# Halving the DRAM token-sum buffers of the second layer's expert stage: scatter, overflow loop and final summation

A Trainium2 kernel in raw Bass, reviewed for correctness before it was run.

## The reference

~~~python
import numpy as np
import jax
import jax.numpy as jnp
def _softmax(x, axis=-1):
    return jax.nn.softmax(x, axis=axis)
def _gelu(x):
    return jax.nn.gelu(x, approximate=True)
def _silu(x):
    return jax.nn.silu(x)
def _sigmoid(x):
    return jax.nn.sigmoid(x)
def _layernorm(x, axis=-1, eps=1e-05):
    m = jnp.mean(x, axis=axis, keepdims=True)
    v = jnp.var(x, axis=axis, keepdims=True)
    return (x - m) / jnp.sqrt(v + eps)
def _scatter_add(tgt, idx, src, axis=0):
    return tgt.at[idx].add(src)
def _segment_sum(src, seg, n):
    return jax.ops.segment_sum(src, seg, n)
kernel_name = 'mk_flamingo_gated_d2_seqx_r8_fec106'
def setup_inputs(seed: int=0):
    np.random.seed(seed)
    _w = jnp.asarray
    def _rec_inputs():
        import jax
        import jax.numpy as jnp
        _rk = jax.random.key(seed)
        x = 0.5 + 0.2887 * jax.random.normal(jax.random.fold_in(_rk, 1), (4, 256, 256), jnp.float32)
        _lenS = 256 - jax.random.randint(jax.random.fold_in(_rk, 7), (4,), 0, max(1, 256 // 4) + 1, jnp.int32)
        _lenS2 = 256 - jax.random.randint(jax.random.fold_in(_rk, 8), (4,), 0, max(1, 256 // 4) + 1, jnp.int32)
        _ctx_512P = jax.random.normal(jax.random.fold_in(_rk, 11), (4, 16, 64), jnp.float32)
        _ctx_512c = jax.random.dirichlet(jax.random.fold_in(_rk, 511), 0.3 * jnp.ones((16,), jnp.float32), (4, 256))
        _ctx_512t = jnp.einsum('bsk,bkd->bsd', _ctx_512c, _ctx_512P)
        _ctx_512t = _ctx_512t * jax.lax.rsqrt(jnp.mean(jnp.square(_ctx_512t)) + 1e-12) * 0.953939
        ctx_512 = -0.000392918 + 0.999932 * (_ctx_512t + 0.3 * jax.random.normal(jax.random.fold_in(_rk, 611), (4, 256, 64), jnp.float32))
        _validS = jnp.arange(256)[None, :] < _lenS[:, None]
        _validS2 = jnp.arange(256)[None, :] < _lenS2[:, None]
        _causal = jnp.tril(jnp.ones((256, 256), dtype=bool))
        mask_SxS2_bk1 = jnp.broadcast_to(_validS2[0:1, :], (256, 256))
        mask_BxS2_bf0 = jnp.logical_not(jnp.ones((4, 256), dtype=bool))
        _g = jax.random.normal(jax.random.fold_in(_rk, 9001), (2, 2), jnp.float32)
        _g = jnp.sign(_g) * jnp.maximum(jnp.abs(_g), 1.0) + (_g == 0) * 1.0
        g_xattn = _g[0]
        g_ffn = _g[1]
        return (x, ctx_512, mask_SxS2_bk1, mask_BxS2_bf0, g_xattn, g_ffn)
    x, ctx_512, mask_SxS2_bk1, mask_BxS2_bf0, g_xattn, g_ffn = _rec_inputs()
    def _L0_xattn_setup():
        import jax, jax.numpy as jnp
        import numpy as np
        B, N, D = (16, 256, 64)
        H = 4
        TOP_K_RATIO = 0.3
        key = jax.random.key(seed)
        k1, k2, k3, k4 = jax.random.split(key, 4)
        h = jax.random.normal(k1, (B, N, D), dtype=jnp.float32)
        adj_raw = jax.random.uniform(k2, (B, N, N), dtype=jnp.float32)
        lim = 1.0 / np.sqrt(D)
        Wq = jax.random.uniform(k3, (D, D), minval=-lim, maxval=lim, dtype=jnp.float32)
        Wk = jax.random.uniform(k4, (D, D), minval=-lim, maxval=lim, dtype=jnp.float32)
        gamma_raw = jnp.float32(-0.85)
        return {'h': h, 'adj_raw': adj_raw, 'Wq': Wq, 'Wk': Wk, 'gamma_raw': gamma_raw}
    _L0_xattn_all = _L0_xattn_setup()
    _L0_xattn_in = {k: v for k, v in _L0_xattn_all.items() if k in ('Wq', 'Wk', 'gamma_raw')}
    del _L0_xattn_all
    def _L0_ffn_setup():
        import jax, jax.numpy as jnp
        import numpy as np
        NUM_EXPERTS = 4
        key = jax.random.key(seed)
        k1, k2, k3 = jax.random.split(key, 3)
        B, N, H = (8, 256, 256)
        E = NUM_EXPERTS
        I = H * 4 // E
        x = jax.random.normal(k1, (B, N, H), dtype=jnp.float32)
        gate_up_proj = jax.random.normal(k2, (E, H, 2 * I), dtype=jnp.float32) * 0.02
        down_proj = jax.random.normal(k3, (E, I, H), dtype=jnp.float32) * 0.02
        return {'x': x, 'gate_up_proj': gate_up_proj, 'down_proj': down_proj}
    _L0_ffn_all = _L0_ffn_setup()
    _L0_ffn_in = {k: v for k, v in _L0_ffn_all.items() if k in ('gate_up_proj', 'down_proj')}
    del _L0_ffn_all
    def _L1_xattn_setup():
        import jax, jax.numpy as jnp
        import numpy as np
        B, S, H = (8, 256, 64)
        key = jax.random.key(seed)
        kq, kk, kqc, kwq, kwk = jax.random.split(key, 5)
        q = jax.random.normal(kq, (B, S, H), dtype=jnp.float32)
        k = jax.random.normal(kk, (B, S, H), dtype=jnp.float32)
        qc_score = jax.random.uniform(kqc, (B, S, S), dtype=jnp.float32)
        attn_mask = jnp.triu(jnp.ones((S, S), dtype=bool), k=1)
        key_padding_mask = jnp.zeros((B, S), dtype=bool)
        scale = 1.0 / np.sqrt(H)
        Wq = jax.random.normal(kwq, (H, H), dtype=jnp.float32) * scale
        Wk = jax.random.normal(kwk, (H, H), dtype=jnp.float32) * scale
        bq = jnp.zeros((H,), dtype=jnp.float32)
        bk = jnp.zeros((H,), dtype=jnp.float32)
        return {'q': q, 'k': k, 'attn_mask': attn_mask, 'key_padding_mask': key_padding_mask, 'qc_score': qc_score, 'Wq': Wq, 'bq': bq, 'Wk': Wk, 'bk': bk}
    _L1_xattn_all = _L1_xattn_setup()
    _L1_xattn_in = {k: v for k, v in _L1_xattn_all.items() if k in ('Wq', 'bq', 'Wk', 'bk')}
    del _L1_xattn_all
    def _L1_ffn_setup():
        import jax, jax.numpy as jnp
        import numpy as np
        NUM_EXPERTS = 64
        TOP_K = 8
        HIDDEN = 256
        INTER = 96
        key = jax.random.key(seed)
        k1, k2, k3, k4, k5 = jax.random.split(key, 5)
        hidden_states = jax.random.normal(k1, (4, 32, HIDDEN), dtype=jnp.float32)
        gate_w = jax.random.normal(k2, (HIDDEN, NUM_EXPERTS), dtype=jnp.float32) * 0.02
        w_gate = jax.random.normal(k3, (NUM_EXPERTS, HIDDEN, INTER), dtype=jnp.float32) * 0.02
        w_up = jax.random.normal(k4, (NUM_EXPERTS, HIDDEN, INTER), dtype=jnp.float32) * 0.02
        w_down = jax.random.normal(k5, (NUM_EXPERTS, INTER, HIDDEN), dtype=jnp.float32) * 0.02
        return {'hidden_states': hidden_states, 'gate_w': gate_w, 'w_gate': w_gate, 'w_up': w_up, 'w_down': w_down}
    _L1_ffn_all = _L1_ffn_setup()
    _L1_ffn_in = {k: v for k, v in _L1_ffn_all.items() if k in ('gate_w', 'w_gate', 'w_up', 'w_down')}
    del _L1_ffn_all
    return {'x': x, 'ctx_512': ctx_512, 'mask_SxS2_bk1': mask_SxS2_bk1, 'mask_BxS2_bf0': mask_BxS2_bf0, 'g_xattn': g_xattn, 'g_ffn': g_ffn, 'L0_xattn_Wq': _L0_xattn_in['Wq'], 'L0_xattn_Wk': _L0_xattn_in['Wk'], 'L0_xattn_gamma_raw': _L0_xattn_in['gamma_raw'], 'L0_ffn_gate_up_proj': _L0_ffn_in['gate_up_proj'], 'L0_ffn_down_proj': _L0_ffn_in['down_proj'], 'L1_xattn_Wq': _L1_xattn_in['Wq'], 'L1_xattn_bq': _L1_xattn_in['bq'], 'L1_xattn_Wk': _L1_xattn_in['Wk'], 'L1_xattn_bk': _L1_xattn_in['bk'], 'L1_ffn_gate_w': _L1_ffn_in['gate_w'], 'L1_ffn_w_gate': _L1_ffn_in['w_gate'], 'L1_ffn_w_up': _L1_ffn_in['w_up'], 'L1_ffn_w_down': _L1_ffn_in['w_down']}
def reference(x, ctx_512, mask_SxS2_bk1, mask_BxS2_bf0, g_xattn, g_ffn, L0_xattn_Wq, L0_xattn_Wk, L0_xattn_gamma_raw, L0_ffn_gate_up_proj, L0_ffn_down_proj, L1_xattn_Wq, L1_xattn_bq, L1_xattn_Wk, L1_xattn_bk, L1_ffn_gate_w, L1_ffn_w_gate, L1_ffn_w_up, L1_ffn_w_down):
    import jax
    import jax.numpy as jnp
    def _L0_xattn_ref(h, adj_raw, Wq, Wk, gamma_raw):
        import jax, jax.numpy as jnp
        import numpy as np
        B, N, D = (16, 256, 64)
        H = 4
        TOP_K_RATIO = 0.3
        b, n, dm = h.shape
        d = dm // H
        Q = (h @ Wq.T).reshape(b, n, H, d).transpose(0, 2, 1, 3)
        K = (h @ Wk.T).reshape(b, n, H, d).transpose(0, 2, 1, 3)
        sim = jnp.einsum('bhnd,bhmd->bnm', Q, K) / (jnp.sqrt(jnp.float32(d)) * H)
        k = max(1, int(n * TOP_K_RATIO))
        topk_vals = jax.lax.top_k(sim, k)[0]
        threshold = topk_vals[:, :, -1:]
        sparse_mask = (sim >= threshold).astype(sim.dtype)
        A_learned = jax.nn.sigmoid(sim) * sparse_mask
        A_learned = (A_learned + jnp.swapaxes(A_learned, -1, -2)) * 0.5
        gamma = jax.nn.sigmoid(gamma_raw)
        return (1.0 - gamma) * adj_raw + gamma * A_learned
    def _L0_ffn_ref(x, gate_up_proj, down_proj):
        import jax, jax.numpy as jnp
        import numpy as np
        NUM_EXPERTS = 4
        B, N, H = x.shape
        E, _, two_I = gate_up_proj.shape
        I = two_I // 2
        G = N // E
        x4 = x.reshape(B, G, E, H)
        gu = jnp.einsum('bgeh,ehd->bged', x4, gate_up_proj)
        gate, up = (gu[..., :I], gu[..., I:])
        inter = jax.nn.silu(gate) * up
        out = jnp.einsum('bgei,eih->bgeh', inter, down_proj)
        return out.reshape(B, N, H)
    def _L1_xattn_ref(q, k, attn_mask, key_padding_mask, qc_score, Wq, bq, Wk, bk):
        import jax, jax.numpy as jnp
        import numpy as np
        B, S, H = (8, 256, 64)
        qp = jnp.einsum('bsh,oh->bso', q, Wq) + bq
        kp = jnp.einsum('bth,oh->bto', k, Wk) + bk
        scaling = jnp.asarray(float(H) ** (-0.5), dtype=qp.dtype)
        scores = jnp.einsum('bsh,bth->bst', qp, kp) * scaling
        scores = scores * qc_score
        mask = attn_mask[None, :, :] | key_padding_mask[:, None, :]
        scores = jnp.where(mask, -jnp.inf, scores)
        return jax.nn.softmax(scores, axis=-1)
    def _L1_ffn_ref(hidden_states, gate_w, w_gate, w_up, w_down):
        import jax, jax.numpy as jnp
        import numpy as np
        NUM_EXPERTS = 64
        TOP_K = 8
        HIDDEN = 256
        INTER = 96
        orig_shape = hidden_states.shape
        x = hidden_states.reshape(-1, orig_shape[-1])
        T = x.shape[0]
        router_logits = x @ gate_w
        probs = jax.nn.softmax(router_logits.astype(jnp.float32), axis=-1)
        top_vals, top_idx = jax.lax.top_k(probs, TOP_K)
        top_vals = top_vals / jnp.sum(top_vals, axis=-1, keepdims=True)
        rw = jnp.zeros((T, NUM_EXPERTS), dtype=x.dtype)
        rw = rw.at[jnp.arange(T)[:, None], top_idx].set(top_vals)
        g = jnp.einsum('th,ehi->tei', x, w_gate)
        u = jnp.einsum('th,ehi->tei', x, w_up)
        h = jax.nn.silu(g) * u
        h = h * rw[:, :, None]
        out = jnp.einsum('tei,eih->th', h, w_down)
        return out.reshape(orig_shape)
    x = x + jnp.tanh(g_xattn[0]) * _L0_xattn_ref(ctx_512, _layernorm(x, axis=-1), L0_xattn_Wq, L0_xattn_Wk, L0_xattn_gamma_raw)
    x = x + jnp.tanh(g_ffn[0]) * _L0_ffn_ref(_layernorm(x, axis=-1), L0_ffn_gate_up_proj, L0_ffn_down_proj)
    x = x + jnp.tanh(g_xattn[1]) * _L1_xattn_ref(ctx_512, ctx_512, mask_SxS2_bk1, mask_BxS2_bf0, _layernorm(x, axis=-1), L1_xattn_Wq, L1_xattn_bq, L1_xattn_Wk, L1_xattn_bk)
    x = x + jnp.tanh(g_ffn[1]) * _L1_ffn_ref(_layernorm(x, axis=-1), L1_ffn_gate_w, L1_ffn_w_gate, L1_ffn_w_up, L1_ffn_w_down)
    return x
_drawn_inputs = setup_inputs
def setup_inputs(seed=0):
    import zlib
    import numpy as np
    out = dict(_drawn_inputs(seed))
    spreads = {'g_ffn': (-1.0, 0.6), 'L1_xattn_bq': (0.0, 0.8), 'L1_xattn_bk': (0.0, 0.8)}
    factors = {'L0_ffn_gate_up_proj': 4.312,
     'L0_ffn_down_proj': 4.308,
     'L1_xattn_Wq': 3.083,
     'L1_xattn_Wk': 3.114,
     'L1_ffn_gate_w': 8.0,
     'L1_ffn_w_gate': 8.0,
     'L1_ffn_w_up': 8.0,
     'L1_ffn_w_down': 8.0}
    for name, (base, spread) in spreads.items():
        noise = np.random.default_rng([zlib.crc32(name.encode()), seed]).standard_normal(out[name].shape)
        drawn = base * np.exp(spread * noise) if base else spread * noise
        out[name] = jnp.asarray(drawn.astype(out[name].dtype))
    for name, factor in factors.items():
        out[name] = (out[name] * factor).astype(out[name].dtype)
    return out
~~~

## The kernel before

This version passed the check below.

Parts that the change does not touch are left out, as marked.

~~~python
from contextlib import ExitStack
import concourse.bass as bass
from concourse import mybir
F32 = mybir.dt.float32
U8 = mybir.dt.uint8
BF16 = mybir.dt.bfloat16
F16 = mybir.dt.float16
I32 = mybir.dt.int32
U32 = mybir.dt.uint32
ALU = mybir.AluOpType
ACT = mybir.ActivationFunctionType
P = 128
EPS = 1e-5
TOP_K_RATIO = 0.3
HEADS0 = 4
TOP_K_EXPERTS = 8
MASKED = -1e35
FLOOR = -1e30
REMOVED = -3e38
N_BANKS = 8
BANK = 512
SLOTS = 96
SUBS = 2
CAP = SLOTS * SUBS
W_RING = 8
X_RING = 9
Y_RING = 4
T_RING = 8
def gated_layers_kernel(nc, x, ctx_in, mask_ss, mask_bs, g_xattn, g_ffn, wq0, wk0, gamma_raw, gate_up, down,
                        wq1, bq1, wk1, bk1, router_w, w_gate_up, w_down, out):
    B, S, D = x.shape
    C = ctx_in.shape[2]
    NT = B * S // P
    HB = S // P
    NE0, _, GU = gate_up.shape
    I0 = GU // 2
    KC = D // P
    IC = I0 // P
    T = B * S
    NE, I1, _ = w_down.shape
    HALF = T // 2
    TE = HALF // NE0
    TOPK = max(1, int(S * TOP_K_RATIO))
    ROUNDS = -(-TOPK // 8)
    SIM_SCALE = 1.0 / (float(C // HEADS0) ** 0.5 * HEADS0)
    SCORE_SCALE = float(C) ** -0.5
    x_f = x.rearrange("b s d -> (b s) d").rearrange("(t p) d -> p t d", p=P)
    out_f = out.rearrange("b s d -> (b s) d").rearrange("(t p) d -> p t d", p=P)
    ctx_f = ctx_in.rearrange("b s d -> (b s) d").rearrange("(t p) d -> p t d", p=P)
    ROW = D + 1 + NE
    UNITS = NE - 1
    LAST_W_LANDED = 32 * (UNITS // W_RING + 1)
    LAST_W, LAST_X, LAST_Y, LAST_T, LAST_TWO = UNITS % W_RING, UNITS % X_RING, UNITS % Y_RING, UNITS % T_RING, UNITS % 2
    MAX_OVER = P // 2
    CLEAR_P = P // 2
    rows_dram = nc.dram_tensor("expert_rows", [NE * T + CAP, ROW], F32, kind="Internal").ap()
    sums_dram = [nc.dram_tensor(f"token_sums{n}", [T + CAP, D], F32, kind="Internal").ap() for n in range(Y_RING)]
    with ExitStack() as stack:
        def sb(name, shape, dt=F32):
            return stack.enter_context(nc.sbuf_tensor(name, shape, dt))
        def sem(name):
            return stack.enter_context(nc.semaphore(name))
        ident = sb("ident", [P, P])
        xs = sb("xs", [P, NT, D])
        ctx_rows = sb("ctx_rows", [P, NT, C])
        ctx_t = sb("ctx_t", [C, T])
        w_rows = sb("w_rows", [C, 4, C])
        w_t = sb("w_t", [C, 4, C])
        bias1 = sb("bias1", [C, 2])
        proj_rows = sb("proj_t", [P, 4, T])
        proj_t = proj_rows[0:C]
        sim = sb("sim", [P, NT, S])
        work = sb("work", [P, NT, S])
        top8 = sb("top8", [P, NT, ROUNDS, 8])
        adj = sb("adj", [P, NT, S])
        scores = sb("scores", [P, NT, S])
        x3 = scores
        mask_s8 = sb("mask_s8", [P, HB, S], U8)
        mask_b8 = sb("mask_b8", [P, B, S], U8)
        pen_s = sb("pen_s", [P, HB, S])
# ... lines 81 to 139 left out
        over_void = sb("over_void", [P, SUBS, P])
        over_target = sb("over_target", [P, SUBS], U32)
        over_w = sb("over_w", [P, SUBS])
        spare_row = sb("spare_row", [P, SUBS])
# ... lines 144 to 147 left out
        cuts = [0, 3 * SUBS * ROW]
        for n in (2 * KC * CAP, 2 * CAP, 2 * CAP):
            cuts.append(cuts[-1] + n)
        x_homes = [(reuse, n) for n in range(3)]
        for home in (sim, work):
            x_homes += [(home[:].rearrange("p t s -> p (t s)"), n) for n in range(3)]
        x_slots = [home[:, n * SUBS * ROW:(n + 1) * SUBS * ROW].rearrange("p (i d) -> p i d", i=SUBS) for home, n in x_homes]
        target = sb("target", [P, T_RING, SUBS], U32)
        slot_w = sb("slot_w", [P, T_RING, SUBS])
        x_slots_t = reuse[:, cuts[1]:cuts[2]].rearrange("p (n k c) -> p n k c", n=2, k=KC)
        silu1 = reuse[0:I1, cuts[2]:cuts[3]].rearrange("p (n c) -> p n c", n=2)
        h1_t = reuse[0:I1, cuts[3]:cuts[4]].rearrange("p (n c) -> p n c", n=2)
        wgu = sb("wgu", [P, W_RING, KC, 2 * I1])
        wd = proj_rows[0:I1].rearrange("p w t -> p (w t)")[:, 0:W_RING * D].rearrange("p (n d) -> p n d", n=W_RING)
        y_slots = down_w[:].rearrange("p e i d -> p (e i d)").rearrange("p (n i d) -> p n i d", n=Y_RING, i=SUBS)
        sums = [t[:].rearrange("p t s -> p (t s)").rearrange("p (t d) -> p t d", d=D) for t in (sim, work, adj, base)]
        psum = stack.enter_context(nc.psum_tensor("psum", [P, N_BANKS, BANK], F32))
        ld = {n: sem("ld_" + n) for n in ("x", "ctx", "w", "bias", "gates", "ms", "mb", "gu", "down", "router")}
# ... lines 166 to 170 left out
        dve_step = sem("dve_step")
        pen_step, pen_ready = sem("pen_step"), sem("pen_ready")
        sig_ready, adj_ready = sem("sig_ready"), sem("adj_ready")
        base_ready = sem("base_ready")
        var_ready, rstd_ready, shift_ready = sem("var_ready"), sem("rstd_ready"), sem("shift_ready")
        top8_ready, rest_ready = sem("top8_ready"), sem("rest_ready")
        ab_ready = sem("ab_ready")
        xn_ready = sem("xn_ready")
        h0_ready = sem("h0_ready")
        ebias_ready, exp_ready, dead_ready = sem("ebias_ready"), sem("exp_ready"), sem("dead_ready")
        l_neg_ready, e_ready, rw_ready = sem("l_neg_ready"), sem("e_ready"), sem("rw_ready")
        consts_ready, rows_ready, rows_cleared = sem("consts_ready"), sem("rows_ready"), sem("rows_cleared")
        x3_ready, x_rows_ready = sem("x3_ready"), sem("x_rows_ready")
        chosen_ready, place_ready, over_diag_ready, over_ready = sem("chosen_ready"), sem("place_ready"), sem("over_diag_ready"), sem("over_ready")
        placed = [sem(f"placed{b}") for b in range(B)]
        x_landed = [sem(f"x_landed{n}") for n in range(X_RING)]
        w_landed = [sem(f"w_landed{n}") for n in range(W_RING)]
        scattered = [sem(f"scattered{n}") for n in range(Y_RING)]
        xt_filled, xt_copied, gu_filled = sem("xt_filled"), sem("xt_copied"), sem("gu_filled")
        silu1_ready, h_ready, y_filled, y_ready = sem("silu1_ready"), sem("h_ready"), sem("y_filled"), sem("y_ready")
        over_x, over_target_ready = sem("over_x"), sem("over_target_ready")
        over_begun = sem("over_begun")
        sums_cleared = sem("sums_cleared")
        sums_landed = [[sem(f"sums_landed{half}_{n}") for n in range(Y_RING)] for half in range(2)]
        tokens_summed = sem("tokens_summed")
        out_ready, stored = sem("out_ready"), sem("stored")
        fills = []
        def add_fill(name, engine):
            fills.append((name, engine))
            return len(fills) - 1
        F_CTX, F_PROJ, F_SIM, F_SCORE = {}, {}, {}, {}
        F_CTX[0] = add_fill("ctx", "act")
        F_W = add_fill("w", "dve")
        F_PROJ[0, 0], F_PROJ[1, 0] = add_fill("q0", "act"), add_fill("k0", "dve")
        F_SIM[0], F_SIM[1] = add_fill("sim", "dve"), add_fill("sim", "act")
        F_CTX[1] = add_fill("ctx", "act")
        F_PROJ[0, 1], F_PROJ[1, 1] = add_fill("q0", "act"), add_fill("k0", "act")
        F_SIM[2], F_SIM[3] = add_fill("sim", "act"), add_fill("sim", "act")
        for w in (2, 3):
            for half in range(2):
                F_PROJ[w, half] = add_fill("proj", "act")
        for b in range(B):
            F_SCORE[b] = add_fill("score", "act")
        F_ADJT, F_XNT, F_YT, F_XNT2, F_LOGIT = {}, {}, {}, {}, {}
        F_GATE, F_UP, F_DOWN = {}, {}, {}
        def add_gate_up_fills(q):
            F_GATE[q], F_UP[q] = add_fill("gate", "act"), add_fill("up", "act")
# ... lines 218 to 242 left out
        F_RANK = {}
# ... lines 244 to 250 left out
        F_COUNT = add_fill("count", "dve")
        F_OVER = add_fill("over", "dve")
# ... lines 253 to 256 left out
        def bank(i):
            return psum[:, i % N_BANKS, :]
        LAYERNORMS = ((0, None), (1, 0), (1, 1), (1, 2), (1, 3), (2, 0), (2, 1), (3, 0), (3, 1), (2, 2), (2, 3), (3, 2), (3, 3))
        def layernorm_count(n, b):
            return LAYERNORMS.index((n, b)) + 1
        def tiles_of(b):
            return range(0, NT) if b is None else range(b * HB, (b + 1) * HB)
        def span(b):
            return slice(tiles_of(b).start, tiles_of(b).stop)
# ... lines 266 to 269 left out
        def xn_bank_view(i, k, permuted):
            src = bank(i)[:, k * S:(k + 1) * S]
            return src.rearrange("p (g e) -> p e g", e=NE0) if permuted else src
        def need(eng, semaphore, n):
            if not (isinstance(n, int) and n <= 0):
                eng.wait_ge(semaphore, n)
# ... lines 276 to 278 left out
        def load_over_expert(eng, j):
            return eng.value_load(over_expert[0:1, bass.ds(j, 1)], min_val=0, max_val=NE - 1)
        SCATTERED = [16 * SUBS * len(range(n, UNITS, Y_RING)) for n in range(Y_RING)]
        block = stack.enter_context(nc.Block())
        @block.sync
        def _(sp):
            sp.dma_start(ctx_rows[:], ctx_f).then_inc(ld["ctx"], 16)
            for i, w in enumerate((wq0, wk0, wq1, wk1)):
                sp.dma_start(w_rows[:, i, :], w).then_inc(ld["w"], 16)
            sp.dma_start(bias1[:, 0:1], bq1.rearrange("(c a) -> c a", a=1)).then_inc(ld["bias"], 16)
            sp.dma_start(bias1[:, 1:2], bk1.rearrange("(c a) -> c a", a=1)).then_inc(ld["bias"], 16)
            sp.dma_start(xs[:], x_f).then_inc(ld["x"], 16)
            sp.dma_start(gates[:, 0:2], g_xattn.rearrange("(a n) -> a n", a=1).to_broadcast([P, 2])).then_inc(ld["gates"], 16)
            sp.dma_start(gates[:, 2:4], g_ffn.rearrange("(a n) -> a n", a=1).to_broadcast([P, 2])).then_inc(ld["gates"], 16)
            sp.dma_start(gates[:, 4:5], gamma_raw.to_broadcast([P, 1])).then_inc(ld["gates"], 16)
            sp.dma_start(mask_s8[:], mask_ss.rearrange("(h p) m -> p h m", p=P)).then_inc(ld["ms"], 16)
            sp.dma_start(mask_b8[:].rearrange("p b s -> p (b s)"), mask_bs.rearrange("(a b) s -> a (b s)", a=1).to_broadcast([P, B * S])).then_inc(ld["mb"], 16)
            for e in range(NE0):
                sp.dma_start(gu_w[:, e], gate_up[e].rearrange("(k p) n -> p k n", p=P)).then_inc(ld["gu"], 16)
            for e in range(NE0):
                sp.dma_start(down_w[:, e], down[e].rearrange("(k p) n -> p k n", p=P)).then_inc(ld["down"], 16)
            sp.dma_start(router[:], router_w.rearrange("(k p) n -> p k n", p=P)).then_inc(ld["router"], 16)
            sp.wait_ge(rows_ready, 3)
            by_expert = rows_dram[0:NE * T].rearrange("(e r) d -> e (r d)", e=NE)
            sp.dma_start(by_expert[:, 0:CAP * ROW].rearrange("e (p n) -> p e n", p=SLOTS),
                         empty_rows[0:SLOTS].rearrange("p (a i) d -> p a (i d)", a=1).to_broadcast([SLOTS, NE, SUBS * ROW])).then_inc(rows_cleared, 16)
            for n in range(Y_RING):
                sp.dma_start(sums_dram[n].rearrange("(r p) d -> p r d", p=CLEAR_P),
                             empty_rows[0:CLEAR_P, 0:1, 0:D].to_broadcast([CLEAR_P, (T + CAP) // CLEAR_P, D])).then_inc(sums_cleared, 16)
            def load_weights(e):
                n = e % W_RING
                need(sp, y_filled, e - W_RING + 1)
                sp.dma_start(wgu[:, n].rearrange("p k n -> p (k n)"), w_gate_up[(e + 1) % NE]).then_inc(w_landed[n], 16)
                sp.dma_start(wd[:, n], w_down[(e + 1) % NE]).then_inc(w_landed[n], 16)
            def load_rows(e):
                n = e % X_RING
                need(sp, xt_copied, e - X_RING + 1)
                sp.dma_start(x_slots[n][0:SLOTS].rearrange("p i d -> p (i d)"),
                             by_expert[e + 1, 0:CAP * ROW].rearrange("(p n) -> p n", p=SLOTS)).then_inc(x_landed[n], 16)
            emptied(sp, F_SCORE[B - 1])
            for e in range(W_RING):
                load_weights(e)
            total_over = load_over(sp)
            for b in range(B):
                sp.wait_ge(placed[b], 16 * HB * TOP_K_EXPERTS)
            for e in range(X_RING):
                load_rows(e)
            for e in range(UNITS):
                if e + W_RING <= UNITS:
                    load_weights(e + W_RING)
                if e + X_RING < UNITS:
                    load_rows(e + X_RING)
            with sp.Fori(0, total_over) as j:
                first = sp.value_load(over_first[0:1, bass.ds(j, 1)], min_val=0, max_val=NE * T)
                e = load_over_expert(sp, j + 1)
                sp.wait_ge(xt_copied, j + UNITS)
                sp.dma_start(x_slots[LAST_X][0:SLOTS].rearrange("p i d -> p (i d)"),
                             rows_dram[bass.ds(first, CAP)].rearrange("(p i) d -> p (i d)", p=SLOTS)).then_inc(over_x, 16)
                sp.wait_ge(y_filled, j + (UNITS + 1))
                sp.dma_start(wgu[:, LAST_W].rearrange("p k n -> p (k n)"), w_gate_up[bass.ds(e, 1)].rearrange("a p n -> p (a n)")).then_inc(w_landed[LAST_W], 16)
                sp.dma_start(wd[:, LAST_W], w_down[bass.ds(e, 1)].rearrange("a p n -> p (a n)")).then_inc(w_landed[LAST_W], 16)
            for n in range(Y_RING):
                if n == LAST_Y:
                    sp.wait_ge(scattered[n], total_over * (16 * SUBS) + SCATTERED[n])
                    sp.sem_inc(over_begun, 1)
                else:
                    sp.wait_ge(scattered[n], SCATTERED[n])
                for half in range(2):
                    tiles = slice(half * NT // 2, (half + 1) * NT // 2)
                    sp.dma_start(sums[n][:, tiles], sums_dram[n][0:T].rearrange("(t p) d -> p t d", p=P)[:, tiles]).then_inc(sums_landed[half][n], 16)
            for t in range(NT):
                sp.wait_ge(out_ready, t + 1)
                sp.dma_start(out_f[:, t], xs[:, t]).then_inc(stored, 16)
            sp.wait_ge(stored, 16 * NT)
            sp.wait_ge(w_landed[LAST_W], total_over * 32 + LAST_W_LANDED)
            sp.sem_inc(over_begun, 1)
        @block.gpsimd
        def _(pool):
            pool.memset(ident[:], 0.0).then_inc(ident_zero, 1)
            pool.wait_ge(ident_zero, 1)
            pool.affine_select(out=ident[:], in_=ident[:], compare_op=ALU.not_equal, fill=1.0, base=0,
                               pattern=[[-1, P]], channel_multiplier=1).then_inc(ident_ready, 1)
            pool.memset(empty_rows[:, :, 0:D], 0.0).then_inc(rows_ready, 1)
            pool.memset(empty_rows[:, :, D + 1:ROW], 0.0).then_inc(rows_ready, 1)
            pool.iota(empty_rows[:, :, D].bitcast(U32), [[1, SUBS]], base=T, channel_multiplier=SUBS).then_inc(rows_ready, 1)
            pool.memset(minus_half[:], -0.5).then_inc(pen_step, 1)
            pool.memset(zeros[:], 0.0).then_inc(consts_ready, 1)
            pool.memset(ones_b[:], 1.0).then_inc(consts_ready, 1)
            pool.memset(ones_f[:], 1.0).then_inc(consts_ready, 1)
            pool.iota(row_id[:], [[0, 1]], base=0, channel_multiplier=1, allow_small_or_imprecise_dtypes=True).then_inc(consts_ready, 1)
            pool.iota(slot_row[:], [[1, SUBS]], base=0, channel_multiplier=SUBS, allow_small_or_imprecise_dtypes=True).then_inc(consts_ready, 1)
            pool.iota(expert_id[:], [[1, NE]], base=0, channel_multiplier=0, allow_small_or_imprecise_dtypes=True).then_inc(consts_ready, 1)
            pool.iota(first_row[:], [[T, NE]], base=1, channel_multiplier=0, allow_small_or_imprecise_dtypes=True).then_inc(consts_ready, 1)
            pool.iota(spare_row[:], [[1, SUBS]], base=T, channel_multiplier=SUBS, allow_small_or_imprecise_dtypes=True).then_inc(consts_ready, 1)
# ... lines 373 to 413 left out
            def place_rows(b, picked_from, picked_to):
                for n in range(picked_from, picked_to):
                    h, k = n // TOP_K_EXPERTS, n % TOP_K_EXPERTS
                    t = b * HB + h
                    if n == 0:
                        pool.wait_ge(rows_cleared, 16)
                        pool.wait_ge(place_ready, b + 1)
                        pool.wait_ge(rw_ready, b + 1)
                        pool.wait_ge(x_rows_ready, HB * (b + 1))
                    pool.indirect_dma_start(rows_dram, bass.IndirectOffsetOnAxis(ap=place_at[:, t, k:k + 1], axis=0),
                                            x_rows[:, t, :], None).then_inc(placed[b], 16)
            PICKS = HB * TOP_K_EXPERTS
            place_rows(0, 0, 2)
            inverse_deviation(2, 2)
            place_rows(0, 2, 4)
            inverse_deviation(2, 3)
            place_rows(0, 4, 10)
            inverse_deviation(3, 2)
            place_rows(0, 10, 13)
            inverse_deviation(3, 3)
            place_rows(0, 13, PICKS)
            for b in range(1, B):
                place_rows(b, 0, PICKS)
            total_over = load_over(pool)
            pool.wait_ge(sums_cleared, 16 * Y_RING)
            def scatter(e):
                n = e % Y_RING
                pool.wait_ge(y_ready, e + 1)
                for i in range(SUBS):
                    pool.indirect_dma_start(sums_dram[n], bass.IndirectOffsetOnAxis(ap=target[0:SLOTS, e % T_RING, i:i + 1], axis=0),
                                            y_slots[0:SLOTS, n, i, :], None, bounds_check=T + CAP - 1, oob_is_err=True, compute_op=ALU.add).then_inc(scattered[n], 16)
            for e in range(UNITS):
                scatter(e)
            with pool.Fori(0, total_over) as j:
                pool.wait_ge(y_ready, j + (UNITS + 1))
                pool.wait_ge(over_target_ready, j + 1)
                pool.sem_inc(over_begun, 1)
                for i in range(SUBS):
                    pool.indirect_dma_start(sums_dram[LAST_Y], bass.IndirectOffsetOnAxis(ap=over_target[0:SLOTS, i:i + 1], axis=0),
                                            y_slots[0:SLOTS, LAST_Y, i, :], None, bounds_check=T + CAP - 1, oob_is_err=True, compute_op=ALU.add).then_inc(scattered[LAST_Y], 16)
        @block.tensor
        def _(pe):
            def begin(i):
                if i >= N_BANKS:
                    emptied(pe, i - N_BANKS)
            pe.wait_ge(ident_ready, 1)
            def transpose_ctx(half):
                begin(F_CTX[half])
                for t in range(NT // 2):
                    last = pe.transpose(bank(F_CTX[half])[0:C, t * P:(t + 1) * P], ctx_rows[:, half * (NT // 2) + t, :], ident[:])
                last.then_inc(bank_filled, 1)
            def project(w, half):
                i = F_PROJ[w, half]
                begin(i)
                pe.matmul(bank(i)[0:C, :], w_t[:, w, :], ctx_t[:, half * HALF:(half + 1) * HALF], start=True, stop=True).then_inc(bank_filled, 1)
            def query_times_key(layer, fill, b):
                begin(fill[b])
                for h in range(HB):
                    t = b * HB + h
                    last = pe.matmul(bank(fill[b])[:, h * S:(h + 1) * S], proj_t[:, 2 * layer, t * P:(t + 1) * P],
                                     proj_t[:, 2 * layer + 1, b * S:(b + 1) * S], start=True, stop=True)
                last.then_inc(bank_filled, 1)
# ... lines 476 to 479 left out
            for i in range(4):
                last = pe.transpose(bank(F_W)[0:C, i * C:(i + 1) * C], w_rows[:, i, :], ident[0:C, 0:C])
            last.then_inc(bank_filled, 1)
            emptied(pe, F_W)
# ... lines 484 to 501 left out
            def transpose_adj(b):
# ... lines 503 to 505 left out
                for h in range(HB):
                    for m in range(HB):
                        last = pe.transpose(bank(i)[:, h * S + m * P:h * S + (m + 1) * P],
                                            adj[:, b * HB + m, h * P:(h + 1) * P], ident[:])
                last.then_inc(bank_filled, 1)
            def transpose_normed(fill, rows, ready, b):
# ... lines 512 to 514 left out
                for k in range(KC):
                    for h in range(HB):
                        last = pe.transpose(bank(i)[:, k * S + h * P:k * S + (h + 1) * P],
                                            rows[:, b * HB + h, k * P:(k + 1) * P], ident[:])
                last.then_inc(bank_filled, 1)
            def expert_down0(q):
# ... lines 521 to 538 left out
            def transpose_y0(b):
# ... lines 540 to 542 left out
                for h in range(HB):
                    for k in range(KC):
                        t = b * HB + h
                        last = pe.transpose(bank(i)[:, h * D + k * P:h * D + (k + 1) * P],
                                            y0_t[:, k, t * P:(t + 1) * P], ident[:])
                last.then_inc(bank_filled, 1)
            def router_logits(b):
# ... lines 550 to 620 left out
            emptied(pe, F_LOGIT[B - 1])
            total_over = load_over(pe)
            def transpose_slots(e):
                n = e % X_RING
                pe.wait_ge(x_landed[n], 16 * (e // X_RING + 1))
                need(pe, xt_copied, e - 1)
                for i in range(SUBS):
                    for k in range(KC):
                        last = pe.transpose(psum[:, e % 2, k * CAP + i * SLOTS:k * CAP + (i + 1) * SLOTS],
                                            x_slots[n][0:SLOTS, i, k * P:(k + 1) * P], ident[0:SLOTS, 0:SLOTS])
                last.then_inc(xt_filled, 1)
            def gate_up1(e):
                n = e % W_RING
                pe.wait_ge(xt_copied, e + 1)
                pe.wait_ge(w_landed[n], 32 * (e // W_RING + 1))
                need(pe, h_ready, e - 1)
                for part in range(2):
                    for k in range(KC):
                        last = pe.matmul(psum[0:I1, 2 + e % 2, part * CAP:(part + 1) * CAP], wgu[:, n, k, part * I1:(part + 1) * I1],
                                         x_slots_t[:, e % 2, k, :], start=k == 0, stop=k == KC - 1)
                last.then_inc(gu_filled, 1)
            def down1(e):
                n = e % W_RING
                pe.wait_ge(h_ready, e + 1)
                need(pe, y_ready, e - 1)
                for i in range(SUBS):
                    last = pe.matmul(psum[0:SLOTS, 4 + e % 2, i * D:(i + 1) * D], h1_t[:, e % 2, i * SLOTS:(i + 1) * SLOTS], wd[:, n, :],
                                     start=True, stop=True)
                last.then_inc(y_filled, 1)
# ... lines 650 to 657 left out
            down1(UNITS - 1)
            with pe.Fori(0, total_over) as j:
                pe.wait_ge(over_x, j * 16 + 16)
                pe.wait_ge(xt_copied, j + UNITS)
                pe.sem_inc(over_begun, 1)
                for i in range(SUBS):
                    for k in range(KC):
                        last = pe.transpose(psum[:, LAST_TWO, k * CAP + i * SLOTS:k * CAP + (i + 1) * SLOTS],
                                            x_slots[LAST_X][0:SLOTS, i, k * P:(k + 1) * P], ident[0:SLOTS, 0:SLOTS])
                last.then_inc(xt_filled, 1)
                pe.wait_ge(xt_copied, j + (UNITS + 1))
                pe.wait_ge(w_landed[LAST_W], j * 32 + LAST_W_LANDED)
                pe.wait_ge(h_ready, j + UNITS)
                pe.sem_inc(over_begun, 1)
                for part in range(2):
                    for k in range(KC):
                        last = pe.matmul(psum[0:I1, 2 + LAST_TWO, part * CAP:(part + 1) * CAP], wgu[:, LAST_W, k, part * I1:(part + 1) * I1],
                                         x_slots_t[:, LAST_TWO, k, :], start=k == 0, stop=k == KC - 1)
                last.then_inc(gu_filled, 1)
                pe.wait_ge(h_ready, j + (UNITS + 1))
                pe.wait_ge(y_ready, j + UNITS)
                pe.sem_inc(over_begun, 1)
                for i in range(SUBS):
                    last = pe.matmul(psum[0:SLOTS, 4 + LAST_TWO, i * D:(i + 1) * D], h1_t[:, LAST_TWO, i * SLOTS:(i + 1) * SLOTS], wd[:, LAST_W, :],
                                     start=True, stop=True)
                last.then_inc(y_filled, 1)
            pe.wait_ge(y_ready, total_over + UNITS)
            pe.sem_inc(over_begun, 1)
            for half in range(2):
                for n in range(Y_RING):
                    pe.wait_ge(sums_landed[half][n], 16)
                for t in range(half * NT // 2, (half + 1) * NT // 2):
                    for n in range(Y_RING):
                        last = pe.matmul(psum[:, t, 0:D], ident[:], sums[n][:, t], start=n == 0, stop=n == Y_RING - 1)
                    last.then_inc(tokens_summed, 1)
        @block.scalar
        def _(act):
            def filled(i):
                act.wait_ge(bank_filled, i + 1)
            def copy_ctx(half):
                filled(F_CTX[half])
                act.copy(ctx_t[:, half * HALF:(half + 1) * HALF], bank(F_CTX[half])[0:C, :]).then_inc(evac["act"], 1)
            def copy_projection(w, half):
                i = F_PROJ[w, half]
                filled(i)
                dst = proj_t[:, w, half * HALF:(half + 1) * HALF]
                if w < 2:
                    act.copy(dst, bank(i)[0:C, :]).then_inc(evac["act"], 1)
                else:
                    act.activation(dst, bank(i)[0:C, :], ACT.Identity, bias=bias1[:, w - 2:w - 1]).then_inc(evac["act"], 1)
            def copy_scaled(dst, fill, b, scale):
                filled(fill[b])
                act.mul(dst[:, span(b)].rearrange("p h s -> p (h s)"), bank(fill[b]), scale).then_inc(evac["act"], 1)
            copy_ctx(0)
            copy_projection(0, 0)
            copy_scaled(sim, F_SIM, 1, SIM_SCALE)
            copy_ctx(1)
# ... lines 715 to 733 left out
            def normalise(n, b):
                act.wait_ge(shift_ready, layernorm_count(n, b))
                for t in tiles_of(b):
                    dst, ready = (x_rows[:, t, 0:D], x_rows_ready) if n == 3 else (xn[:, t], xn_ready)
                    act.activation(dst, xs[:, t], ACT.Identity, bias=shift[:, n, t:t + 1], scale=rstd[:, n, t:t + 1]).then_inc(ready, 1)
            def evacuate_xnt(fill, permuted, b):
# ... lines 740 to 820 left out
            act.preload_act_table(ACT.Silu)
            total_over = load_over(act)
            def silu_gate(e):
                act.wait_ge(gu_filled, e + 1)
                need(act, h_ready, e - 1)
                act.activation(silu1[:, e % 2], psum[0:I1, 2 + e % 2, 0:CAP], ACT.Silu).then_inc(silu1_ready, 1)
            def copy_y(e):
                n = e % Y_RING
                act.wait_ge(y_filled, e + 1)
                need(act, scattered[n], 16 * SUBS * (e // Y_RING))
                for i in range(SUBS):
                    last = act.activation(y_slots[0:SLOTS, n, i], psum[0:SLOTS, 4 + e % 2, i * D:(i + 1) * D], ACT.Copy,
                                          scale=slot_w[0:SLOTS, e % T_RING, i:i + 1])
                last.then_inc(y_ready, 1)
            for e in range(UNITS):
# ... lines 836 to 838 left out
            copy_y(UNITS - 1)
            with act.Fori(0, total_over) as j:
                act.wait_ge(gu_filled, j + (UNITS + 1))
                act.wait_ge(h_ready, j + UNITS)
                act.activation(silu1[:, LAST_TWO], psum[0:I1, 2 + LAST_TWO, 0:CAP], ACT.Silu).then_inc(silu1_ready, 1)
                act.wait_ge(y_filled, j + (UNITS + 1))
                act.wait_ge(scattered[LAST_Y], j * (16 * SUBS) + SCATTERED[LAST_Y])
                for i in range(SUBS):
                    last = act.activation(y_slots[0:SLOTS, LAST_Y, i], psum[0:SLOTS, 4 + LAST_TWO, i * D:(i + 1) * D], ACT.Copy,
                                          scale=over_w[0:SLOTS, i:i + 1])
                last.then_inc(y_ready, 1)
        @block.vector
        def _(dve):
# ... lines 852 to 875 left out
            def keep_top(b):
                emptied(dve, F_SIM[b])
                tiles = range(b * HB, (b + 1) * HB)
                for r in range(ROUNDS):
                    for t in tiles:
                        if r:
                            dve.wait_ge(rest_ready, t % HB + 1 + HB * ((ROUNDS - 1) * b + r - 1))
                        dve.max(top8[:, t, r], (work if r else sim)[:, t]).then_inc(top8_ready, 1)
                    if r < ROUNDS - 1:
                        for t in tiles:
                            dve.wait_ge(top8_ready, t % HB + 1 + HB * (ROUNDS * b + r))
                            dve.match_replace(work[:, t], top8[:, t, r], (work if r else sim)[:, t], REMOVED).then_inc(rest_ready, 1)
                dve.wait_ge(top8_ready, HB * ROUNDS * (b + 1))
                dve.wait_ge(sig_ready, b + 1)
# ... lines 890 to 929 left out
            def add_softmax(b):
# ... lines 931 to 941 left out
                link(last)
                dve.sem_inc(dead_ready, 1)
            def choose_experts(b):
                tiles, both = tiles_of(b), span(b)
# ... lines 946 to 1035 left out
            link(dve.tensor_tensor(over_of[:, 1:2], over_of[:, 1:2], over_of[:, 3:4], ALU.add))
            link(dve.tensor_scalar(over_of[:, 1:2], over_of[:, 1:2], float(CAP), None, ALU.mult))
            link(dve.scalar_tensor_tensor(out=list_scratch[:, 2], in0=expert_id[:], scalar=over_of[:, 0:1], in1=counts[:],
                                          op0=ALU.is_equal, op1=ALU.mult, accum_out=over_of[:, 2:3]))
            link(dve.tensor_tensor(over_of[:, 2:3], over_of[:, 2:3], over_of[:, 1:2], ALU.subtract))
            link(dve.scalar_tensor_tensor(out=over_of[:, 1:2], in0=over_of[:, 0:1], scalar=float(T), in1=over_of[:, 1:2], op0=ALU.mult, op1=ALU.add))
            for n in range(3):
                last = dve.tensor_scalar(over_diag[:, n], ident[:], over_of[:, n:n + 1], None, ALU.mult)
            last.then_inc(over_diag_ready, 1)
            filled(F_OVER)
# ... lines 1046 to 1050 left out
            emptied(dve, F_OVER)
            dve.sem_inc(over_ready, 1)
            total_over = load_over(dve)
            def copy_slots_t(e):
                dve.wait_ge(xt_filled, e + 1)
                need(dve, gu_filled, e - 1)
                need(dve, scattered[e % Y_RING], 16 * SUBS * ((e - T_RING) // Y_RING + 1))
                dve.tensor_copy(target[0:SLOTS, e % T_RING], x_slots[e % X_RING][0:SLOTS, :, D].bitcast(U32))
                dve.tensor_copy(slot_w[0:SLOTS, e % T_RING], x_slots[e % X_RING][0:SLOTS, :, D + e + 2])
                dve.tensor_copy(x_slots_t[:, e % 2].rearrange("p k n -> p (k n)"), psum[:, e % 2, 0:KC * CAP]).then_inc(xt_copied, 1)
            def up_times_silu1(e):
                dve.wait_ge(silu1_ready, e + 1)
                need(dve, y_filled, e - 1)
                dve.tensor_tensor(h1_t[:, e % 2], silu1[:, e % 2], psum[0:I1, 2 + e % 2, CAP:2 * CAP], ALU.mult).then_inc(h_ready, 1)
            copy_slots_t(0)
            copy_slots_t(1)
            for e in range(UNITS):
                up_times_silu1(e)
                if e + 2 < UNITS:
                    copy_slots_t(e + 2)
            with dve.Fori(0, total_over) as j:
                e = load_over_expert(dve, j)
                dve.wait_ge(over_x, j * 16 + 16)
                dve.wait_ge(scattered[LAST_Y], j * (16 * SUBS) + SCATTERED[LAST_Y])
                dve.tensor_copy(over_w[0:SLOTS], x_slots[LAST_X][0:SLOTS, :, bass.ds(e + D + 1, 1)].rearrange("p i a -> p (i a)"))
                for i in range(SUBS):
                    last = dve.scalar_tensor_tensor(out=over_target[0:SLOTS, i:i + 1], in0=x_slots[LAST_X][0:SLOTS, i, D:D + 1].bitcast(U32),
                                                    scalar=spare_row[0:SLOTS, i:i + 1], in1=over_void[0:SLOTS, i, bass.ds(j, 1)],
                                                    op0=ALU.min, op1=ALU.max)
                last.then_inc(over_target_ready, 1)
                dve.wait_ge(xt_filled, j + (UNITS + 1))
                dve.wait_ge(gu_filled, j + UNITS)
                dve.tensor_copy(x_slots_t[:, LAST_TWO].rearrange("p k n -> p (k n)"), psum[:, LAST_TWO, 0:KC * CAP]).then_inc(xt_copied, 1)
                dve.wait_ge(silu1_ready, j + (UNITS + 1))
                dve.wait_ge(y_filled, j + UNITS)
                dve.tensor_tensor(h1_t[:, LAST_TWO], silu1[:, LAST_TWO], psum[0:I1, 2 + LAST_TWO, CAP:2 * CAP], ALU.mult).then_inc(h_ready, 1)
            dve.wait_ge(x3_ready, NT)
            for t in range(NT):
                dve.wait_ge(tokens_summed, t + 1)
                dve.tensor_tensor(xs[:, t], psum[:, t, 0:D], x3[:, t], ALU.add).then_inc(out_ready, 1)
_INS = ["x", "ctx_512", "mask_SxS2_bk1", "mask_BxS2_bf0", "g_xattn", "g_ffn", "L0_xattn_Wq", "L0_xattn_Wk",
        "L0_xattn_gamma_raw", "L0_ffn_gate_up_proj", "L0_ffn_down_proj", "L1_xattn_Wq", "L1_xattn_bq", "L1_xattn_Wk",
        "L1_xattn_bk", "L1_ffn_gate_w"]
def kernel(**inputs):
# ... lines 1095 to 1100 left out
    for name in _INS:
# ... lines 1102 to 1105 left out
        args.append(nc.dram_tensor(f"in_{name}", a.shape, _mybir.dt.from_np(a.dtype), kind="ExternalInput").ap())
    gate_up = _np.concatenate([_np.asarray(inputs["L1_ffn_w_gate"]), _np.asarray(inputs["L1_ffn_w_up"])], axis=2)
    n_experts, d_model, d_both = gate_up.shape
    gate_up = gate_up.reshape(n_experts, d_model // P, P, d_both).transpose(0, 2, 1, 3).reshape(n_experts, P, -1)
    for name, a in (("L1_ffn_w_gate_up", gate_up), ("L1_ffn_w_down", inputs["L1_ffn_w_down"])):
        a = _np.ascontiguousarray(a)
        arrays[f"in_{name}"] = a
        args.append(nc.dram_tensor(f"in_{name}", a.shape, _mybir.dt.from_np(a.dtype), kind="ExternalInput").ap())
    x = arrays["in_x"]
    out = nc.dram_tensor("out_0", x.shape, _mybir.dt.from_np(x.dtype), kind="ExternalOutput").ap()
# ... lines 1116 to 1119 left out
~~~

## The change

The expert outputs of the last layer are scatter-added into DRAM token sums, one buffer per slot of the four-deep output ring. The change keeps the ring of four SBUF output slots but folds the DRAM sums into two buffers, chosen by ring slot modulo `SUMS`. This halves the clears, the loads back into SBUF and the identity matmuls that add the buffers. Each scatter now waits for the scatter two units earlier, which shares its buffer, and the buffer that the overflow loop does not use is loaded back early.

~~~diff
--- before.py
+++ after.py
@@ -24,8 +24,9 @@
 CAP = SLOTS * SUBS
 W_RING = 8
 X_RING = 9
 Y_RING = 4
+SUMS = 2
 T_RING = 8
 def gated_layers_kernel(nc, x, ctx_in, mask_ss, mask_bs, g_xattn, g_ffn, wq0, wk0, gamma_raw, gate_up, down,
                         wq1, bq1, wk1, bk1, router_w, w_gate_up, w_down, out):
     B, S, D = x.shape
@@ -53,9 +54,9 @@
     LAST_W, LAST_X, LAST_Y, LAST_T, LAST_TWO = UNITS % W_RING, UNITS % X_RING, UNITS % Y_RING, UNITS % T_RING, UNITS % 2
     MAX_OVER = P // 2
     CLEAR_P = P // 2
     rows_dram = nc.dram_tensor("expert_rows", [NE * T + CAP, ROW], F32, kind="Internal").ap()
-    sums_dram = [nc.dram_tensor(f"token_sums{n}", [T + CAP, D], F32, kind="Internal").ap() for n in range(Y_RING)]
+    sums_dram = [nc.dram_tensor(f"token_sums{n}", [T + CAP, D], F32, kind="Internal").ap() for n in range(SUMS)]
     with ExitStack() as stack:
         def sb(name, shape, dt=F32):
             return stack.enter_context(nc.sbuf_tensor(name, shape, dt))
         def sem(name):
@@ -190,9 +191,9 @@
         silu1_ready, h_ready, y_filled, y_ready = sem("silu1_ready"), sem("h_ready"), sem("y_filled"), sem("y_ready")
         over_x, over_target_ready = sem("over_x"), sem("over_target_ready")
         over_begun = sem("over_begun")
         sums_cleared = sem("sums_cleared")
-        sums_landed = [[sem(f"sums_landed{half}_{n}") for n in range(Y_RING)] for half in range(2)]
+        sums_landed = [[sem(f"sums_landed{half}_{n}") for n in range(SUMS)] for half in range(2)]
         tokens_summed = sem("tokens_summed")
         out_ready, stored = sem("out_ready"), sem("stored")
         fills = []
         def add_fill(name, engine):
@@ -301,9 +302,9 @@
             sp.wait_ge(rows_ready, 3)
             by_expert = rows_dram[0:NE * T].rearrange("(e r) d -> e (r d)", e=NE)
             sp.dma_start(by_expert[:, 0:CAP * ROW].rearrange("e (p n) -> p e n", p=SLOTS),
                          empty_rows[0:SLOTS].rearrange("p (a i) d -> p a (i d)", a=1).to_broadcast([SLOTS, NE, SUBS * ROW])).then_inc(rows_cleared, 16)
-            for n in range(Y_RING):
+            for n in range(SUMS):
                 sp.dma_start(sums_dram[n].rearrange("(r p) d -> p r d", p=CLEAR_P),
                              empty_rows[0:CLEAR_P, 0:1, 0:D].to_broadcast([CLEAR_P, (T + CAP) // CLEAR_P, D])).then_inc(sums_cleared, 16)
             def load_weights(e):
                 n = e % W_RING
@@ -337,16 +338,18 @@
                 sp.wait_ge(y_filled, j + (UNITS + 1))
                 sp.dma_start(wgu[:, LAST_W].rearrange("p k n -> p (k n)"), w_gate_up[bass.ds(e, 1)].rearrange("a p n -> p (a n)")).then_inc(w_landed[LAST_W], 16)
                 sp.dma_start(wd[:, LAST_W], w_down[bass.ds(e, 1)].rearrange("a p n -> p (a n)")).then_inc(w_landed[LAST_W], 16)
             for n in range(Y_RING):
-                if n == LAST_Y:
-                    sp.wait_ge(scattered[n], total_over * (16 * SUBS) + SCATTERED[n])
-                    sp.sem_inc(over_begun, 1)
-                else:
+                if n != LAST_Y:
                     sp.wait_ge(scattered[n], SCATTERED[n])
+            def load_sums(n):
                 for half in range(2):
                     tiles = slice(half * NT // 2, (half + 1) * NT // 2)
                     sp.dma_start(sums[n][:, tiles], sums_dram[n][0:T].rearrange("(t p) d -> p t d", p=P)[:, tiles]).then_inc(sums_landed[half][n], 16)
+            load_sums(1 - LAST_Y % SUMS)
+            sp.wait_ge(scattered[LAST_Y], total_over * (16 * SUBS) + SCATTERED[LAST_Y])
+            sp.sem_inc(over_begun, 1)
+            load_sums(LAST_Y % SUMS)
             for t in range(NT):
                 sp.wait_ge(out_ready, t + 1)
                 sp.dma_start(out_f[:, t], xs[:, t]).then_inc(stored, 16)
             sp.wait_ge(stored, 16 * NT)
@@ -434,23 +437,24 @@
             place_rows(0, 13, PICKS)
             for b in range(1, B):
                 place_rows(b, 0, PICKS)
             total_over = load_over(pool)
-            pool.wait_ge(sums_cleared, 16 * Y_RING)
+            pool.wait_ge(sums_cleared, 16 * SUMS)
             def scatter(e):
                 n = e % Y_RING
                 pool.wait_ge(y_ready, e + 1)
+                need(pool, scattered[(e - SUMS) % Y_RING], 16 * SUBS * ((e - SUMS) // Y_RING + 1))
                 for i in range(SUBS):
-                    pool.indirect_dma_start(sums_dram[n], bass.IndirectOffsetOnAxis(ap=target[0:SLOTS, e % T_RING, i:i + 1], axis=0),
+                    pool.indirect_dma_start(sums_dram[n % SUMS], bass.IndirectOffsetOnAxis(ap=target[0:SLOTS, e % T_RING, i:i + 1], axis=0),
                                             y_slots[0:SLOTS, n, i, :], None, bounds_check=T + CAP - 1, oob_is_err=True, compute_op=ALU.add).then_inc(scattered[n], 16)
             for e in range(UNITS):
                 scatter(e)
             with pool.Fori(0, total_over) as j:
                 pool.wait_ge(y_ready, j + (UNITS + 1))
                 pool.wait_ge(over_target_ready, j + 1)
                 pool.sem_inc(over_begun, 1)
                 for i in range(SUBS):
-                    pool.indirect_dma_start(sums_dram[LAST_Y], bass.IndirectOffsetOnAxis(ap=over_target[0:SLOTS, i:i + 1], axis=0),
+                    pool.indirect_dma_start(sums_dram[LAST_Y % SUMS], bass.IndirectOffsetOnAxis(ap=over_target[0:SLOTS, i:i + 1], axis=0),
                                             y_slots[0:SLOTS, LAST_Y, i, :], None, bounds_check=T + CAP - 1, oob_is_err=True, compute_op=ALU.add).then_inc(scattered[LAST_Y], 16)
         @block.tensor
         def _(pe):
             def begin(i):
@@ -683,13 +687,13 @@
                 last.then_inc(y_filled, 1)
             pe.wait_ge(y_ready, total_over + UNITS)
             pe.sem_inc(over_begun, 1)
             for half in range(2):
-                for n in range(Y_RING):
+                for n in range(SUMS):
                     pe.wait_ge(sums_landed[half][n], 16)
                 for t in range(half * NT // 2, (half + 1) * NT // 2):
-                    for n in range(Y_RING):
-                        last = pe.matmul(psum[:, t, 0:D], ident[:], sums[n][:, t], start=n == 0, stop=n == Y_RING - 1)
+                    for n in range(SUMS):
+                        last = pe.matmul(psum[:, t, 0:D], ident[:], sums[n][:, t], start=n == 0, stop=n == SUMS - 1)
                     last.then_inc(tokens_summed, 1)
         @block.scalar
         def _(act):
             def filled(i):
~~~

## The check

The check is the build for the chip, then a run in the instruction-level simulator with its race detector on. The run must end, and the outputs must be finite and agree with the reference within bounds. The ways it can end:

A. it passes
B. a data race: two accesses to the same memory (SBUF, PSUM or DRAM) that nothing orders, a PSUM bank conflict among them
C. a semaphore race: a wait that different increments can meet, or an increment or clear that is not ordered with a wait and can change what the wait sees
D. deadlock or hang: instructions wait on each other for ever, whether the build finds the cycle, the simulator stops, or the run times out
E. NaN or inf turns up in an output or on the way
F. wrong values: finite, but they differ from the reference by more than the check allows
G. a read of memory that was never written or still holds another tile's data, or an access out of bounds
H. the build refuses the kernel: no space, an operand or instruction that the hardware rules do not allow, or a check of the builder such as low-precision accumulation
I. the chip stops the program with an error

## The review, before the run

Constants: NE = 64, so UNITS = 63. LAST_Y = 63 % 4 = 3 and LAST_Y % SUMS = 1. Buffer 0 takes ring slots 0 and 2. Buffer 1 takes slots 1 and 3, and also the `Fori` units.

**Ordering between scatters in the unrolled loop.** Scatters e and e-2 now share a buffer, and both accumulate, so each reads and writes its rows. The new wait is `need(pool, scattered[(e - SUMS) % Y_RING], 16 * SUBS * ((e - SUMS) // Y_RING + 1))`. For e = 0 and 1 the count is 0 and the wait is skipped. For e = 2 it is slot 2... (e-2) % 4 = 0 at 32, which is scatter 0 complete. For e = 62 it is slot 0 at 512, which is 16 scatters of 32, ending with scatter 60. Nothing later on that semaphore has been issued, so the count is exact. Safe.

**Two sub-DMAs of one scatter.** They go unordered into one buffer, as before. Their tokens are distinct within an expert and the spare rows are distinct. Unchanged.

**Overflow loop.** This is the place that deserves the least trust. Its destination changed from its own buffer 3 to `sums_dram[LAST_Y % SUMS]`, which is buffer 1, but its waits did not change: `pool.wait_ge(y_ready, j + (UNITS + 1))` and `pool.wait_ge(over_target_ready, j + 1)`. Unit 63 + j needs the previous writer of buffer 1 to be finished. For j = 0 that writer is scatter 61, slot 1, complete only at `scattered[1] >= 512`.

Looking for that order elsewhere:
- ACT before `y_ready` 64 waits `scattered[LAST_Y]` at 480, which is scatter 59.
- ACT in `copy_y(61)` waits `scattered[1]` at 32 * 15 = 480, which is scatter 57.
- ACT in `copy_y(62)` waits slot 2 at 480, which is scatter 58.
- DVE before `over_target_ready` waits `scattered[LAST_Y]` at 480, again scatter 59.
- Pool in scatter 61 waits for scatter 59, and in scatter 62 for scatter 60.
- SP waits `scattered[1]` at 512 only after its own loop, and that does not hold Pool back.

No path covers scatter 61. In the old code buffer 3 was last written by scatter 59, so ACT's wait was enough. Issue from one Pool queue is no order either: the Trainium skill's DMA page says that DMAs through one engine are unordered, and that an accumulating DMA must wait on the semaphore of an earlier access to the same bytes.

**Does the loop run?** The units load `by_expert[e + 1]`, experts 1 to 63. Weight load 63 fetches `(e + 1) % NE` = expert 0 into LAST_W, and the PE loop's first trip waits for exactly that load (32 * 8 = 256). Expert 0 is therefore processed only in the `Fori`, so at least one trip runs whatever the routing. The list-building lines are not shown, but this structure needs it.

**Do the bytes overlap?** Experts 62 and 0 may share tokens. Empty slots target `T + SUBS * p + i` for every expert. With about 128 tokens in 192 slots on average, the two scatters very probably share spare rows. A lost token addition would also give a wrong value.

**Later trips.** ACT's `scattered[LAST_Y]` wait at j * 32 + 480 orders trip j after trip j-1. Safe.

**Load back.** SP waits for slots 0, 1 and 2, then calls `load_sums(0)`. Buffer 0's writers are slots 0 and 2, both complete, and the loop never touches it. `load_sums(1)` follows the wait on slot 3 with `total_over`, and slot 1 is already waited. Safe.

**SBUF reuse.** Sums go to `sim` and `work`, which hold x slots 3 to 8. Scatter 62 complete implies that those slots were transposed and copied. LAST_X = 0 lies in `reuse`. Safe.

**Counts and PSUM.** Two clears match `16 * SUMS`. PE waits both `sums_landed` per half, and start and stop flags follow SUMS. Bank use is unchanged. No unwritten buffer is read.

**Deadlock and build.** The wait added to Pool is only on its own earlier DMAs, so it adds no cycle. Nothing grows.

A 10%, B 82%, C 2%, D 1%, E 0.5%, F 3%, G 0.5%, H 0.5%, I 0.5%.

Forecast: B.

## The result

The version failed with a data race.

~~~text
RaceCondition: Single-core race (core 0)
READ(token_sums1) without proper synchronization with prior op WRITE(token_sums1) that updates scattered1 to 512, but this READ only waited on scattered1 >= 480. Both are SDMA packets (numbered per (queue, engine) ring, over the whole run, in the order their producers registered them): prior is packet #187 on SWDGE queue 0 (qPoolDynamic) engine 1; current is packet #190 on SWDGE queue 0 (qPoolDynamic) engine 1: same ring (engine 1), but no packet from #187 up to (not including) #190 carries DMB, and a bit on the later packet itself orders nothing before it. Remedy: DMB on the earlier packet (o [cut]
Prior Instruction I-1309 :  PL DMACopy out=[dt.float32@token_sums1_set:[[256, 1216], [1, 256]]] in=[dt.float32@down_w_set+768:[[2048, 96], [1, 256]], dt.uint32@target_set+11:[[16, 96], [1, 1]], R[Pool_val_1215_1307]] queue=qPoolDynamic mode=Copy oob_is_err=True cce_op=AluOpType.add single_packet=False ant_dge_precooked=False  update:S[scattered1]+=16
Current Instruction I-1332 :  PL DMACopy out=[dt.float32@token_sums1_set:[[256, 1216], [1, 256]]] in=[dt.float32@down_w_set+1536:[[2048, 96], [1, 256]], dt.uint32@over_target_set:[[2, 96], [1, 1]], R[Pool_val_1215_1330]] queue=qPoolDynamic mode=Copy oob_is_err=True cce_op=AluOpType.add single_packet=False ant_dge_precooked=False  update:S[scattered3]+=16
~~~

## The repair

A later version passed the same check. Against the failing version:

~~~diff
--- before.py
+++ after.py
@@ -442,18 +442,20 @@
             def scatter(e):
                 n = e % Y_RING
                 pool.wait_ge(y_ready, e + 1)
                 need(pool, scattered[(e - SUMS) % Y_RING], 16 * SUBS * ((e - SUMS) // Y_RING + 1))
                 for i in range(SUBS):
                     pool.indirect_dma_start(sums_dram[n % SUMS], bass.IndirectOffsetOnAxis(ap=target[0:SLOTS, e % T_RING, i:i + 1], axis=0),
                                             y_slots[0:SLOTS, n, i, :], None, bounds_check=T + CAP - 1, oob_is_err=True, compute_op=ALU.add).then_inc(scattered[n], 16)
             for e in range(UNITS):
                 scatter(e)
+            for n in range(LAST_Y % SUMS, Y_RING, SUMS):
+                pool.wait_ge(scattered[n], SCATTERED[n])
             with pool.Fori(0, total_over) as j:
                 pool.wait_ge(y_ready, j + (UNITS + 1))
                 pool.wait_ge(over_target_ready, j + 1)
                 pool.sem_inc(over_begun, 1)
                 for i in range(SUBS):
                     pool.indirect_dma_start(sums_dram[LAST_Y % SUMS], bass.IndirectOffsetOnAxis(ap=over_target[0:SLOTS, i:i + 1], axis=0),
                                             y_slots[0:SLOTS, LAST_Y, i, :], None, bounds_check=T + CAP - 1, oob_is_err=True, compute_op=ALU.add).then_inc(scattered[LAST_Y], 16)
         @block.tensor
         def _(pe):
~~~

## Why

**The fault.** The loop's destination changed to `sums_dram[LAST_Y % SUMS]`, but the waits in front of it stayed as they were. LAST_Y is 63 % 4 = 3, so `LAST_Y % SUMS` is 1. Before the change the overflow loop shared DRAM buffer 3 only with ring slot 3. After it, the loop shares buffer 1 with ring slots 1 and 3.

The unrolled `scatter(e)` received a wait for the other slot of its buffer: `need(pool, scattered[(e - SUMS) % Y_RING], 16 * SUBS * ((e - SUMS) // Y_RING + 1))`. The `Fori` continues the sequence at unit 63 without it. For e = 63 that formula gives slot 1 at 32 * (61 // 4 + 1) = 512.

**How the message arises.**
- The prior instruction reads `target_set+11`. With two words per entry that is entry 5, i = 1. It takes its data from `down_w_set+768`, which is ring slot 1, i = 1.
- Slot 1's units are 1, 5, ..., 61, sixteen of them. The increment to 512 is therefore the end of unit 61, and 61 % 8 = 5 agrees.
- The current instruction uses `over_target_set` at offset 0 and `down_w_set+1536`, which is slot 3, i = 0. It is the loop's first sub-DMA. The message does not print the trip. The first trip is the earliest one that is exposed.
- The reported 480 is what ACT asks in `copy_y(61)`, 32 * 15, and what Pool asks before scatter 59. Both reach no further than scatter 57.
- The waits on `scattered[LAST_Y]` at 480 cover scatter 59, the last unrolled unit of slot 3.

Nothing Pool has seen shows that scatter 61 has landed. The access is called a READ because an accumulating DMA reads its destination. The message also rejects queue order: both packets are on the same ring and no barrier lies between them.

**The repair.** The new loop `for n in range(LAST_Y % SUMS, Y_RING, SUMS)` visits n = 1 and n = 3.
- For n = 1, Pool waits for `scattered[1]` at 512 before the `Fori`. That is the wait that removes the race. Pool cannot issue any overflow accumulate until scatter 61 has landed. It is a real completion wait, so it cures the fault.
- For n = 3, the wait is 480. Pool had already waited for that value before scatter 61, since (61 - 2) % 4 = 3 and 32 * (59 // 4 + 1) = 480. By this count it is redundant.
- Later trips need nothing more. ACT's wait on `scattered[LAST_Y]` at j * 32 + 480 precedes `y_ready`, which Pool awaits.

The repair changes nothing else, and the version with it passed. The n = 1 wait alone is not run.

**Not settled.** Both access patterns print the whole 1216-row buffer. Whether the checker compared the rows actually addressed, and whether the two DMAs shared a token in this run, is not shown. The two sub-DMAs of one scatter are also unordered on one buffer and were accepted in the passing versions. That hints at a finer comparison, but does not prove one. The numerical effect of the race was not measured.

## On a chip

Yes, it can do harm wherever expert 0 and unit 61's expert share a token: the Trainium skill's page on DMA bandwidth and descriptors says that nothing holds the bytes between an accumulate's read and its write, so another write landing in between is lost, even on the same ring. That token would then miss an expert's contribution without any error. How often this would happen on a chip is not shown by any run above.

## The review in hindsight

The review named the fault, the place and the letter. The step that decided it was comparing the loop's unchanged waits with its new buffer, then asking for the previous writer of buffer 1: "that writer is scatter 61, slot 1, complete only at `scattered[1] >= 512`". It then listed the waits on ACT, DVE, Pool and SP and found none that covered it. It also argued from `by_expert[e + 1]` and `w_gate_up[(e + 1) % NE]` that expert 0 is processed only in the loop, so the path is not an idle one.

Two weaknesses did not affect the outcome. The review gave shared spare rows as the likeliest overlap. Sub-DMAs of equal i can share them, but rows from T up are never loaded back, because `load_sums` takes `[0:T]`. The reported pair is i = 1 against i = 0, and by `T + SUBS * p + i` empty slots of those two address different spare rows. The overlap that matters for the output is a shared token, which the review named first but did not weigh. The sentence on e = 2 is also muddled: it first names slot 2 and then uses slot 0.

## What to carry to other kernels

When several ring slots are folded onto fewer destination buffers, list every writer of each merged buffer again, including loops written apart from the main one. For each writer, compute the semaphore value at which each earlier writer to the same buffer is complete, and look for a wait, direct or through a chain, that asks for at least that value. A wait on the writer's own slot does not by itself order it after a different slot's accumulate that was issued later than the one waited for, and issue from the same DMA queue does not by itself order two accumulates. For accumulating DMAs to common bytes, wait for the earlier one's full completion count.
